# A change to a kernel

A Trainium2 kernel in raw Bass. Each change is traced through the code before it is run; then its result is given, and at the end why.

## The inputs

From the reference program:

~~~python
kernel_name = 'mk_xattn_ffn_d1_seqx_r4_51f25f'
~~~

The reference program's inputs, by name, type and shape:

~~~text
x: float32 [4, 512, 512]
itok_BxS_13_99985: int32 [4, 512]
ctx_2048: float32 [4, 512, 512]
L0_ffn_router_w: float32 [8, 512]
L0_ffn_wg: float32 [8, 512, 512]
L0_ffn_wu: float32 [8, 512, 512]
L0_ffn_wd: float32 [8, 512, 512]
~~~

## The kernel

This version passes the check below. Parts that the changes do not touch are left out, as marked.

~~~python
from contextlib import ExitStack
import concourse.bass as bass
from concourse import mybir
ALU = mybir.AluOpType
ACT = mybir.ActivationFunctionType
X = mybir.AxisListType.X
F32 = mybir.dt.float32
F32R = mybir.dt.float32r
BF16 = mybir.dt.bfloat16
F16 = mybir.dt.float16
I16 = mybir.dt.int16
I32 = mybir.dt.int32
U32 = mybir.dt.uint32
P = 128
N = 2048
D = 512
K = D // P
TILES = N // P
E1, E2 = 4, 8
B1 = TILES + E1 - 1
B2 = TILES + E2 - 1
MATS = 3 * E2
# ... lines 23 to 29 stand in the diff
ROW = D + 8
RSTD, INV, SCALE, NEG, TOKEN = range(D, D + 5)
BEYOND = 1.0e9
EARLY, EARLY_AFTER = 5, 14
FULL = 9
# ... lines 35 to 41 stand in the diff
EXTRA = (21, 22)
ORDER = [m for m in range(MATS) if m not in EXTRA]
ABOVE = 2
assert len(ORDER) == TICKS + ABOVE
SUM_PIECES = 4
EXTRA_CUTS = (0, 704, 1376, 2048)
# ... lines 48 to 54 left out
def moe_program(nc, x_in, tokens_in, ctx_in, router_in, weights_in, out):
    with ExitStack() as whole:
        stack = [whole]
        def sb(name, shape, dt):
            return stack[-1].enter_context(nc.sbuf_tensor(name, shape, dt))
        def sem(name):
            return whole.enter_context(nc.semaphore(name))
        x1_rows = nc.dram_tensor("x1_rows", [SCRATCH_ROWS, ROW], F32).ap()
        bank = [whole.enter_context(nc.psum_tensor(f"bank{i}", [P, D], F32)) for i in range(8)]
        ternary = sb("ternary", [P, MATS * K * D], BF16)
        staged = [sb(f"staged{i}", [P, K * D], F32) for i in range(2)]
        x = [sb(f"x{i}", [P, D], F32) for i in range(RING)]
        hT_hi = sb("hT_hi", [P, D], F32R)
# ... lines 68 to 74 left out
        ident16 = sb("ident16", [P, P], BF16)
        before = sb("before", [P, P], F32)
        before16 = sb("before16", [P, P], BF16)
        from16 = sb("from16", [P, P], BF16)
# ... lines 79 to 84 stand in the diff
        minus_one = sb("minus_one", [P, B2], F32)
        token1 = sb("token1", [P, TILES], F32)
        token1_i = sb("token1_i", [P, TILES], I32)
        token_ids = sb("token_ids", [P, TILES], I32)
        at_least = sb("at_least", [P, (E1 + 1) * TILES], F32)
        member = sb("member", [P, E1 * TILES], F32)
        scan = sb("scan", [P, E1 * TILES], F32)
# ... lines 92 to 98 stand in the diff
        valid = sb("valid", [P, B1], U32)
        pad1 = sb("pad1", [P, B1], F32)
        gather1 = sb("gather1", [P, B1], I32)
        expert1_f = sb("expert1_f", [P, B1], F32)
        expert1 = sb("expert1", [P, B1], I32)
        router = sb("router", [P, K * E2], F32)
        router_sum = sb("router_sum", [P, E2], F32)
        abs_sum = sb("abs_sum", [P, 2 * len(ORDER)], F32)
        dump = sb("dump", [P, K * D // SUM_PIECES], BF16)
# ... lines 108 to 121 left out
        store_at = [sb(f"store_at{i}", [P, 1], I32) for i in range(ROWS)]
# ... lines 123 to 125 left out
        counts, full, taken = sb("counts", [P, E2], F32), sb("full", [P, E2], I32), sb("taken", [P, E2], F32)
        ends = sb("ends", [P, E2], I32)
# ... lines 128 to 138 left out
        base = sb("base", [P, B2], I32)
        bound = sb("bound", [P, E2], I32)
        expert2_f = sb("expert2_f", [P, B2], F32)
        expert2 = sb("expert2", [P, B2], I32)
# ... lines 143 to 149 left out
        with ExitStack() as inner:
            stack.append(inner)
            h = sb("h", [P, D], F32)
            hT_lo = sb("hT_lo", [P, D], F32R)
            ctx_hi = sb("ctx_hi", [P, E1 * K * D], F32R)
            ctx_lo = sb("ctx_lo", [P, E1 * K * D], F32R)
# ... lines 156 to 165 left out
        def spare(matrix, n, dt):
            first = matrix * K * D
            return ternary[:, first:first + n].bitcast(dt)
        row_hot = spare(12, TILES * P, F16).rearrange("p (t r) -> p t r", t=TILES)
        block_hot = spare(13, TILES * B1, F16).rearrange("p (t b) -> p t b", t=TILES)
        ones_wide = spare(14, 2 * E1 * TILES, F32)
        ctx_raw = [spare(16 + 2 * e, 2 * K * D, F32) for e in range(E1)]
        assert EXTRA[1] == MATS - 2
        extra = ctx_raw[E1 - 1]
        def cols_of(slots, col, n=1):
            if slots[0] < EARLY:
                tile, first = staged[slots[0] // 3], slots[0] % 3
            else:
                tile, first = late_rows, slots[0] - EARLY
            if len(slots) == 1:
                return tile[:, first * ROW + col:first * ROW + col + n]
            three = tile[:, first * ROW:(first + len(slots)) * ROW].rearrange("p (s c) -> p s c", c=ROW)
            return three[:, :, col:col + n]
        hT_ps, pT_ps, x1T_ps, y_ps = bank[0], bank[1], bank[2], bank[3]
        a_ps = [bank[4], bank[5]]
        counts_ps, mean_ps, logits_ps = bank[6][:, 0:E2], bank[6], bank[7]
        tT_ps = [bank[i][:, 0:D // 2].bitcast(BF16) for i in (0, 5)]
        g_ps, u_ps = [bank[4], bank[3]], [bank[1], bank[2]]
        rT_ps, d_ps = bank[7][:, 0:D // 2].bitcast(BF16), bank[6]
        router_ps = bank[4][:, 0:E2]
# ... lines 191 to 196 stand in the diff
        router_sum_ready, router_mean_ready, centred = (
            sem(n) for n in ("router_sum_ready", "router_mean_ready", "centred"))
        sorting, sort_pe, placing = sem("sorting"), sem("sort_pe"), sem("placing")
        hot_ready, pool_hot_ready = sem("hot_ready"), sem("pool_hot_ready")
        table_read, sorted1, experts1_ready, tables1_ready, gathering = (
            sem(n) for n in ("table_read", "sorted1", "experts1_ready", "tables1_ready", "gathering"))
        staged_in = [sem(f"staged_in{i}") for i in range(2)]
        abs_ready, mean_ready, w_mean_ready, w_scale_ready = (
            sem(n) for n in ("abs_ready", "mean_ready", "w_mean_ready", "w_scale_ready"))
        dve_part, act_part, cut_ready = sem("dve_part"), sem("act_part"), sem("cut_ready")
        extra_in, extra_abs_ready, extra_total_ready, extra_mean_ready, extra_scale_ready, extra_part = (
            sem(n) for n in ("extra_in", "extra_abs_ready", "extra_total_ready", "extra_mean_ready", "extra_scale_ready",
                             "extra_part"))
        x_in_sem = [sem(f"x_in{i}") for i in range(RING)]
        stats_ready, moments_ready, var_ready, rstd1_ready = (
            sem(n) for n in ("stats_ready", "moments_ready", "var_ready", "rstd1_ready"))
        h_ready, hT_ready, hT_hi_ready, hT_lo_ready = (sem(n) for n in ("h_ready", "hT_ready", "hT_hi_ready", "hT_lo_ready"))
        a_ready, sil_ready, p_ready = (sem(n) for n in ("a_ready", "sil_ready", "p_ready"))
        pT_ready, pT_hi_ready, pT_lo_ready = (sem(n) for n in ("pT_ready", "pT_hi_ready", "pT_lo_ready"))
        y_ready, x1_ready, mean2_ready, norm2 = (sem(n) for n in ("y_ready", "x1_ready", "mean2_ready", "norm2"))
        squares_ready, largest_ready = sem("squares_ready"), sem("largest_ready")
        x1T_ready, x1T_copied, logits_ready = (sem(n) for n in ("x1T_ready", "x1T_copied", "logits_ready"))
        best_ready, choice_ready, onehot_ready = sem("best_ready"), sem("choice_ready"), sem("onehot_ready")
        ranked, index_ready, counted, counts_read = (sem(n) for n in ("ranked", "index_ready", "counted", "counts_read"))
        store_at_ready = sem("store_at_ready")
        row_out = [sem(f"row_out{i}") for i in range(ROWS)]
        filler_out, bound_ready, filled = sem("filler_out"), sem("bound_ready"), sem("filled")
        slots_ready, experts2_ready, blocks_ready = (sem(n) for n in ("slots_ready", "experts2_ready", "blocks_ready"))
        x1_in = [sem(f"x1_in{s}") for s in range(B2)]
        sizes = sem("sizes")
        t8_ready, tT_ready, qT_ready = (sem(n) for n in ("t8_ready", "tT_ready", "qT_ready"))
        g_ready, u_ready, relu_ready, relu2_ready = (sem(n) for n in ("g_ready", "u_ready", "relu_ready", "relu2_ready"))
        prod_ready, amax_ready, inv_ready, r_scale_ready, out_scale_ready = (
            sem(n) for n in ("prod_ready", "amax_ready", "inv_ready", "r_scale_ready", "out_scale_ready"))
        r8_ready, rT_ps_ready, rT_ready = (sem(n) for n in ("r8_ready", "rT_ps_ready", "rT_ready"))
        d_ready, out_ready, out_done = sem("d_ready"), sem("out_ready"), sem("out_done")
        POOL_TILES = TILES * 2 // 7
# ... lines 234 to 239 left out
        def _(sp):
            sp.dma_start(token_ids[:, :], tokens_in).then_inc(token_in, 16)
            sp.dma_start(router[:, :], router_in).then_inc(router_landed, 16)
            def load_context(e):
                sp.dma_start(ctx_raw[e], ctx_in[e]).then_inc(ctx_in_sem[e], 16)
            def load_weights(i):
                if i >= 2:
                    sp.wait_ge(dve_part, i - 1)
                    sp.wait_ge(act_part, i - 1)
                sp.dma_start(staged[i % 2][:, :], weights_in[ORDER[i]]).then_inc(staged_in[i % 2], 16)
            load_context(0)
# ... lines 251 to 256 stand in the diff
                load_weights(i)
                if i == 2:
                    sp.wait_ge(made, 12)
                    sp.dma_start(x1_rows[FILLER_BLOCK:SCRATCH_ROWS], filler[:, :]).then_inc(filler_out, 16)
                if i == FIRST_PIECE[0] + ABOVE:
                    sp.wait_ge(ctx_lo_ready, E1)
                    sp.dma_start(extra, weights_in[EXTRA[0]]).then_inc(extra_in, 16)
                if i == FIRST_PIECE[1] + ABOVE + 1:
                    sp.wait_ge(extra_part, SCALE_PIECES)
                    sp.dma_start(extra, weights_in[EXTRA[1]]).then_inc(extra_in, 16)
            def load(s):
                first = sp.value_load(base[0:1, s:s + 1], min_val=0, max_val=SCRATCH_ROWS - P)
                sp.dma_start(cols_of([s], 0, ROW), x1_rows[bass.ds(first, P)]).then_inc(x1_in[s], 16)
            sp.wait_ge(slots_ready, 1)
            for b in range(EARLY_AFTER - ROWS + 1, EARLY_AFTER + 1):
                sp.wait_ge(row_out[b % ROWS], landed(b))
            for s in range(EARLY):
                if s % 3 == 0:
                    sp.wait_ge(dve_part, len(ORDER) - 1 + s // 3)
                    sp.wait_ge(act_part, len(ORDER) - 1 + s // 3)
                load(s)
            sp.wait_ge(slots_ready, 2)
            for b in range(B1 - ROWS, B1):
                sp.wait_ge(row_out[b % ROWS], landed(b))
            sp.wait_ge(y_ready, B1)
            for s in range(EARLY, FULL):
                load(s)
            sp.wait_ge(bound_ready, 1)
            for e in range(E2):
                last = sp.value_load(bound[0:1, e:e + 1], min_val=0, max_val=FILLER_BLOCK - P)
                sp.dma_start(x1_rows[bass.ds(last, P)], filler[:, :]).then_inc(filled, 16)
            sp.wait_ge(filled, E2 * 16)
            sp.wait_ge(filler_out, 16)
# ... lines 290 to 292 left out
        def _(pool):
            pool.iota(iota_i[:, :], [[1, P]], base=0, channel_multiplier=0).then_inc(made, 1)
            pool.iota(token1_i[:, :], [[P, TILES]], base=1, channel_multiplier=1).then_inc(made, 1)
            pool.memset(ones_wide, 1.0).then_inc(made, 1)
            pool.memset(before[:, :], 0.0).then_inc(made, 1)
            pool.memset(ones[:, :], 1.0).then_inc(made, 1)
# ... lines 299 to 312 left out
            pool.memset(expert_step[:, 2 * E2:], 0.0).then_inc(made, 1)
            pool.memset(offset[:, 0:1], 0.0).then_inc(made, 1)
            pool.memset(run_start[:, 2 * E2:], float(FILLER_BLOCK)).then_inc(made, 1)
# ... lines 316 to 325 stand in the diff
                if b >= RING:
                    pool.wait_ge(x1_ready, b - RING + 1)
                pool.indirect_dma_start(x[b % RING][:, :], None, x_in,
                                        bass.IndirectOffsetOnAxis(ap=gather1[:, b:b + 1], axis=0),
# ... lines 330 to 338 left out
            def quantising(b):
# ... lines 340 to 343 left out
                pool.tensor_scalar(s[:, 2:3], s[:, 1:2], 1e-10 / D, 1e-10 * EPS, ALU.mult, ALU.add).then_inc(norm2, 1)
                pool.tensor_copy(r[:, TOKEN:TOKEN + 1].bitcast(I32), gather1[:, b:b + 1]).then_inc(norm2, 1)
# ... lines 346 to 351 left out
            def store(b):
# ... lines 353 to 358 left out
                pool.tensor_scalar(at[:, :], index_f[b % 2][:, :], pad1[:, b:b + 1], None, ALU.add)\
# ... lines 360 to 365 left out
            pool.wait_ge(sorted1, 1)
            gather(0)
            pool.memset(fence[:, :], 0.0).then_inc(gathering, 1)
# ... lines 369 to 381 left out
            def chained(ins):
                n_sizes[0] += 1
                ins.then_inc(sizes, 1)
                pool.wait_ge(sizes, n_sizes[0])
            def steps_of(slots):
                slots = list(slots)
                few = slice(slots[0], slots[-1] + 1)
# ... lines 389 to 394 left out
            def factors_of(slots):
                few = slice(slots[0], slots[-1] + 1)
# ... lines 397 to 406 left out
            def scatter(b):
                pool.wait_ge(out_ready, b + 1)
                pool.indirect_dma_start(out, bass.IndirectOffsetOnAxis(ap=cols_of([b], TOKEN).bitcast(I32), axis=0),
# ... lines 410 to 427 left out
        def _(act):
            act.preload_act_table(ACT.Silu)
            def high_halves(e):
                act.wait_ge(ctx_in_sem[e], 16)
                nc.scalar.activation(ctx_hi[:, e * K * D:(e + 1) * K * D], ctx_raw[e], ACT.Copy)\
                    .then_inc(ctx_hi_ready, 1)
            def sum_abs(i):
                if i >= len(ORDER):
                    return
                m = ORDER[i]
                if m > EXTRA[1]:
                    act.wait_ge(extra_part, SCALE_PIECES * len(EXTRA))
                act.wait_ge(staged_in[i % 2], 16 * (i // 2 + 1))
                nc.scalar.activation(ternary[:, m * K * D:(m + 1) * K * D], staged[i % 2][:, :], ACT.Abs,
                                     accum_out=abs_sum[:, 2 * i:2 * i + 1]).then_inc(abs_ready, 1)
            def scale_part(i):
                m = ORDER[i]
                act.wait_ge(w_scale_ready, i + 1)
                nc.scalar.activation(ternary[:, m * K * D + DVE_COLS:(m + 1) * K * D].bitcast(I16),
                                     staged[i % 2][:, DVE_COLS:], ACT.Copy, scale=w_scale[:, m:m + 1])\
                    .then_inc(act_part, 1)
            def sum_piece(x, j):
                n = K * D // SUM_PIECES
# ... lines 451 to 456 left out
            def scale_piece(x, j):
                m, first, end = EXTRA[x], EXTRA_CUTS[j], EXTRA_CUTS[j + 1]
# ... lines 459 to 463 left out
                nc.scalar.activation(ternary[:, m * K * D + first:m * K * D + end].bitcast(I16),
                                     extra[:, first:end], ACT.Copy, scale=w_scale[:, m:m + 1])\
# ... lines 466 to 480 left out
            def silu(b):
                if not 0 <= b < B1:
                    return
                act.wait_ge(a_ready, b + 1)
                if b >= 1:
                    act.wait_ge(pT_ready, b)
                nc.scalar.activation(p[:, :], a_ps[b % 2][:, :], ACT.Silu).then_inc(sil_ready, 1)
# ... lines 488 to 494 left out
            def evict_hT(b):
                if not 0 <= b < B1:
                    return
                act.wait_ge(hT_ready, b + 1)
                if b >= 1:
                    act.wait_ge(a_ready, b)
                nc.scalar.activation(hT_hi[:, :], hT_ps[:, :], ACT.Copy).then_inc(hT_hi_ready, 1)
            def evict_tT(b):
# ... lines 503 to 507 left out
                else:
                    act.wait_ge(a_ready, B1)
# ... lines 510 to 534 left out
                nc.scalar.activation(r8[:, :], prod[b % 2][:, :], ACT.Copy, scale=fac[b % 2][:, 2:3])\
                    .then_inc(r8_ready, 1)
            high_halves(0)
            sum_abs(0)
# ... lines 539 to 556 stand in the diff
                evict_pT(t - 1)
                square(t - 2)
                scale_part(t + ABOVE)
                silu(t)
                evict_x1T(t - 2)
                evict_hT(t + 1)
                if t in EXTRA_SCALES:
                    scale_piece(*EXTRA_SCALES[t])
                sum_abs(t + 1 + ABOVE)
# ... lines 566 to 581 left out
        def _(dve):
            chain = sem("chain")
            count = [0]
            def link(ins):
                count[0] += 1
                ins.then_inc(chain, 1)
# ... lines 588 to 594 stand in the diff
            dve.wait_ge(token_in, 16)
            for e in range(1, E1):
                last = dve.tensor_scalar(at_least[:, e * TILES:(e + 1) * TILES], token_ids[:, :],
                                         float(e * ID_STEP), None, ALU.is_ge)
            link(last)
# ... lines 600 to 605 stand in the diff
            link(dve.tensor_reduce(per_expert, m3, X, ALU.add))
            link(dve.tensor_tensor(earlier[:, :], scan[:, :], member[:, :], ALU.subtract))
            dve.sem_inc(sorting, 1)
            dve.wait_ge(router_landed, 16)
            dve.tensor_reduce(router_sum[:, :], router[:, :].rearrange("p (k e) -> p e k", k=K), X,
                              ALU.add).then_inc(router_sum_ready, 1)
            dve.wait_ge(made, 8)
            dve.tensor_copy(ident16[:, :], ident[:, :])
# ... lines 614 to 656 stand in the diff
            dve.tensor_scalar(ebase16[:, :], iota[:, 0:E2], float(CAP // P), None, ALU.mult).then_inc(consts_ready, 1)
            router3 = router[:, :].rearrange("p (k e) -> p k e", k=K)
            dve.wait_ge(router_mean_ready, 1)
# ... lines 660 to 670 stand in the diff
                dve.tensor_scalar(w_mean[:, m:m + 1], mean_ps[:, 64 + 2 * i:65 + 2 * i], 1.0 / (D * D), EPS,
                                  ALU.mult, ALU.max).then_inc(w_mean_ready, 1)
            def scale_of(i):
                m = ORDER[i]
                dve.wait_ge(w_mean_ready, i + 1)
                dve.reciprocal(w_scale[:, m:m + 1], w_mean[:, m:m + 1]).then_inc(w_scale_ready, 1)
            def scale_part(i):
                m = ORDER[i]
                dve.wait_ge(w_scale_ready, i + 1)
                dve.tensor_scalar(ternary[:, m * K * D:m * K * D + DVE_COLS].bitcast(I16),
                                  staged[i % 2][:, 0:DVE_COLS], w_scale[:, m:m + 1], None, ALU.mult)\
                    .then_inc(dve_part, 1)
            def limit(m):
                cols = slice(m * K * D, (m + 1) * K * D)
                dve.tensor_scalar(ternary[:, cols], ternary[:, cols].bitcast(I16), 1.0, -1.0, ALU.min, ALU.max)\
# ... lines 686 to 690 left out
            def extra_total(x, i):
                dve.wait_ge(extra_abs_ready, SUM_PIECES * (x + 1))
                dve.tensor_reduce(abs_sum[:, 2 * i + 1:2 * i + 2], extra_sum[:, SUM_PIECES * x:SUM_PIECES * (x + 1)],
                                  X, ALU.add).then_inc(extra_total_ready, 1)
# ... lines 695 to 705 left out
            def moments_of(b):
                if not 0 <= b < B1:
                    return
                dve.wait_ge(x_in_sem[b % RING], 16 * (b // RING + 1))
                dve.bn_stats(stats[:, :], x[b % RING][:, :]).then_inc(stats_ready, 1)
            def variance(b):
                if not 0 <= b < B1:
                    return
                dve.wait_ge(stats_ready, b + 1)
                dve.bn_aggr(moments[b % 2][:, :], stats[:, :]).then_inc(moments_ready, 1)
                dve.wait_ge(moments_ready, b + 1)
                dve.tensor_scalar(var_eps[b % 2][:, :], moments[b % 2][:, 1:2], EPS, None, ALU.add)\
                    .then_inc(var_ready, 1)
            def normalise(b):
                if not 0 <= b < B1:
                    return
                dve.wait_ge(rstd1_ready, b + 1)
                if b >= 1:
                    dve.wait_ge(hT_ready, b)
                dve.tensor_scalar(h[:, :], x[b % RING][:, :], moments[b % 2][:, 0:1], rstd1[b % 2][:, :],
                                  ALU.subtract, ALU.mult).then_inc(h_ready, 1)
            def hT_rest(b):
                if not 0 <= b < B1:
                    return
                dve.wait_ge(hT_hi_ready, b + 1)
                dve.tensor_tensor(hT_lo[:, :], hT_ps[:, :], hT_hi[:, :].bitcast(F32), ALU.subtract)\
                    .then_inc(hT_lo_ready, 1)
            def gate(b):
                if not 0 <= b < B1:
                    return
                dve.wait_ge(sil_ready, b + 1)
                dve.tensor_tensor(p[:, :], a_ps[b % 2][:, :], p[:, :], ALU.mult).then_inc(p_ready, 1)
            def pT_rest(b):
                if not 0 <= b < B1:
                    return
                dve.wait_ge(pT_hi_ready, b + 1)
                if b >= 1:
                    dve.wait_ge(y_ready, b)
                dve.tensor_tensor(pT_lo[:, :], pT_ps[:, :], pT_hi[:, :].bitcast(F32), ALU.subtract)\
                    .then_inc(pT_lo_ready, 1)
            def residual(b):
# ... lines 747 to 753 left out
                dve.scalar_tensor_tensor(row[b % ROWS][:, 0:D], y_ps[:, :], 1.0, x[b % RING][:, :], ALU.mult,
                                         ALU.add, accum_out=ln2[b % 2][:, 0:1]).then_inc(x1_ready, 1)
# ... lines 756 to 776 left out
            def one_hot(b):
# ... lines 778 to 782 left out
                dve.tensor_scalar(onehot[b % 2][:, :], iota[:, 0:E2], best_at[:, 0:1], valid[:, b:b + 1],
                                  ALU.is_equal, ALU.mult).then_inc(onehot_ready, 1)
# ... lines 785 to 792 left out
            def next_link(ins):
                count[0] += 1
                ins.then_inc(chain, 1)
            def after_links():
                dve.wait_ge(chain, count[0])
            def reached_table(slots, slot, runs, reached, part_of):
                n = len(slots)
                few = slice(slots[0], slots[0] + n)
                wide = [P, n, runs]
# ... lines 802 to 815 left out
                dve.scalar_tensor_tensor(base[:, few], slot[:, few], float(P), slot_base[:, few],
                                         ALU.mult, ALU.add).then_inc(slots_ready, 1)
# ... lines 818 to 825 left out
            def early_slots():
# ... lines 827 to 830 left out
                dve.sem_inc(counts_read, 1)
# ... lines 832 to 854 left out
            def late_slots():
# ... lines 856 to 862 left out
                dve.sem_inc(counts_read, 1)
# ... lines 864 to 867 left out
                dve.tensor_tensor(lengths[:, left], full[:, :], taken[:, :], ALU.subtract)
                dve.tensor_tensor(lengths[:, last], ends[:, :], full[:, :], ALU.subtract)
                next_link(dve.scalar_tensor_tensor(run_start[:, last], full[:, :], float(P), ebase[:, :],
                                                   ALU.mult, ALU.add))
                yield
                after_links()
                next_link(dve.tensor_tensor_scan(slot_ends[:, :], ones[:, 0:RUNS], lengths[:, :], float(EARLY),
                                                 ALU.mult, ALU.add))
                yield
                after_links()
                next_link(dve.tensor_tensor(first_slot[:, :], slot_ends[:, :], lengths[:, :], ALU.subtract))
                yield
                after_links()
                dve.tensor_scalar(slot_of[:, few], iota[:, few], first_slot[:, RUNS - 1:RUNS], None, ALU.min)
                next_link(dve.scalar_tensor_tensor(offset[:, 1:], first_slot[:, :], -float(P), run_start[:, :],
                                                   ALU.mult, ALU.add))
# ... lines 884 to 901 left out
            def by_slot(slots, is_expert, part_of):
                n = len(slots)
                few = slice(slots[0], slots[0] + n)
                wide = [P, n, E2]
# ... lines 906 to 908 left out
                next_link(dve.tensor_tensor(flag, iota[:, None, 0:E2].to_broadcast(wide),
                                            expert2_f[:, few, None].to_broadcast(wide), ALU.is_equal))
                yield
                for mean, by_block in ((gu_mean, gu_block), (gud_mean, gud_block)):
                    after_links()
                    next_link(dve.tensor_tensor(part3, flag, mean[:, None, :].to_broadcast(wide), ALU.mult))
                    yield
                    after_links()
                    next_link(dve.tensor_reduce(by_block[:, few], part3, X, ALU.add))
                    yield
                after_links()
                dve.sem_inc(blocks_ready, 1)
            def quantise(b):
# ... lines 922 to 928 left out
                dve.tensor_scalar(t8[b % 2][:, :], cols_of([b], 0, D), cols_of([b], NEG), cols_of([b], SCALE),
                                  ALU.add, ALU.mult).then_inc(t8_ready, 1)
# ... lines 931 to 958 left out
            def output(b):
                if not 0 <= b < B2:
                    return
                dve.wait_ge(d_ready, b + 1)
                dve.wait_ge(out_scale_ready, b + 1)
# ... lines 964 to 1005 stand in the diff
                residual(t - 2)
                top_logits(t - 3)
                negative_mean(t - 2)
# ... lines 1009 to 1019 left out
                pT_rest(t - 1)
                next(interlude, None)
                normalise(t + 1)
# ... lines 1023 to 1027 left out
                scale_part(t + ABOVE)
                next(interlude, None)
                gate(t)
# ... lines 1031 to 1033 left out
                moments_of(t + 2)
                next(interlude, None)
                hT_rest(t + 1)
                next(interlude, None)
                variance(t + 2)
# ... lines 1039 to 1088 left out
        @block.tensor
        def _(pe):
            pe.wait_ge(made, 6)
            pe.wait_ge(sorting, 1)
# ... lines 1093 to 1099 stand in the diff
            for i in range(TILES - POOL_TILES):
                pe.wait_ge(hot_ready, i + 1)
                last = pe.matmul(bank[6][:, 0:B1], row_hot[:, POOL_TILES + i, :], block_hot[:, POOL_TILES + i, :],
                                 start=(i == 0), stop=(i == TILES - POOL_TILES - 1))
                if i < POOL_TILES:
                    pe.wait_ge(pool_hot_ready, i + 1)
                    pe.matmul(bank[6][:, 0:B1], row_hot[:, i, :], block_hot[:, i, :], start=False, stop=False)
            last.then_inc(sort_pe, 1)
            pe.wait_ge(table_read, 1)
            pe.wait_ge(consts_ready, 1)
            pe.matmul(counts_ps, ones16[:, :], ebase16[:, :], start=True, stop=True)
            def transpose1(ps, src):
# ... lines 1112 to 1120 stand in the diff
                                         start=(n == 0 and k == 0), stop=(n == 2 and k == K - 1))
                return last
            expert_of = {}
            def load_expert(b):
                if 0 <= b < B1:
                    expert_of[b] = pe.value_load(expert1[0:1, b:b + 1], min_val=0, max_val=E1 - 1)
            def sum_mean(i):
                t = i - ABOVE
                n = 2 if t in EXTRA_MEAN else 1
                pe.wait_ge(abs_ready, i + 1)
                if n == 2:
                    pe.wait_ge(extra_total_ready, EXTRA_MEAN[t] + 1)
                if i >= 1:
                    pe.wait_ge(w_mean_ready, i)
                pe.matmul(mean_ps[:, 64 + 2 * i:64 + 2 * i + n], ones[:, :], abs_sum[:, 2 * i:2 * i + n],
                          start=False, stop=True, skip_group_check=True).then_inc(mean_ready, 1)
            def transpose_h(b):
                if not 0 <= b < B1:
                    return
                pe.wait_ge(h_ready, b + 1)
                if b >= 1:
                    pe.wait_ge(hT_lo_ready, b)
                transpose1(hT_ps, h).then_inc(hT_ready, 1)
# ... lines 1144 to 1159 stand in the diff
                pe.wait_ge(p_ready, b + 1)
                if b >= 1:
                    pe.wait_ge(pT_lo_ready, b)
                transpose1(pT_ps, p).then_inc(pT_ready, 1)
            def second_product(b):
# ... lines 1165 to 1169 left out
                product1(y_ps, pT_hi, pT_lo, expert_of[b]).then_inc(y_ready, 1)
# ... lines 1171 to 1177 left out
            def logits(b):
# ... lines 1179 to 1183 left out
                for k in range(K):
                    last = pe.matmul(logits_ps[:, 0:E2], x1T[:, k * P:(k + 1) * P],
                                     router[:, k * E2:(k + 1) * E2], start=(k == 0), stop=(k == K - 1))
# ... lines 1187 to 1201 left out
            def transpose2(ps, src):
                for k in range(K):
                    last = pe.transpose(ps[:, k * P:(k + 1) * P], src[:, k * P:(k + 1) * P].bitcast(BF16),
                                        ident16[:, :])
                return last
            def product2(ps, left, e, kind):
                for k in range(K):
                    last = pe.matmul(ps[:, :], left[:, k * P:(k + 1) * P],
                                     ternary[:, bass.ds(e * (3 * K * D) + (kind * K + k) * D, D)],
                                     start=(k == 0), stop=(k == K - 1))
# ... lines 1212 to 1219 left out
            def transpose_q(b):
# ... lines 1221 to 1225 left out
                else:
                    pe.wait_ge(*((hT_lo_ready, B1), (p_ready, B1 - 1))[b])
# ... lines 1228 to 1259 left out
            def down_product(b):
# ... lines 1261 to 1265 left out
                elif b < B2 - 3:
                    pe.wait_ge(out_ready, b)
                elif b == B2 - 3:
                    pe.wait_ge(qT_ready, B2 - 1)
                elif b == B2 - 2:
                    pe.wait_ge(relu_ready, B2 - 1)
                else:
                    pe.wait_ge(prod_ready, B2 - 1)
                product2(down_bank(b), rT[b % 2], ffn_expert[b], 2).then_inc(d_ready, 1)
            def warm_up(n):
# ... lines 1276 to 1284 stand in the diff
            transpose_h(0)
            warm_up(WARM_UP[2])
# ... lines 1287 to 1299 stand in the diff
                first_product(t)
                load_expert(t + 1)
                rank(t - 3)
                transpose_x1(t - 2)
# ... lines 1304 to 1336 left out
def kernel(x, itok_BxS_13_99985, ctx_2048, L0_ffn_router_w, L0_ffn_wg, L0_ffn_wu, L0_ffn_wd):
# ... lines 1338 to 1340 left out
    def chunked(w):
        n = w.shape[0]
        w = w.transpose(0, 2, 1).reshape(n, K, P, w.shape[1])
        return np.ascontiguousarray(w.transpose(0, 2, 1, 3).reshape(n, P, -1))
    wg, wu, wd = (np.asarray(w) for w in (L0_ffn_wg, L0_ffn_wu, L0_ffn_wd))
    arrays = {
        "x_rows": np.ascontiguousarray(np.asarray(x).reshape(N, D)),
        "token_ids_in": np.ascontiguousarray(np.asarray(itok_BxS_13_99985).reshape(TILES, P).T),
# ... lines 1349 to 1359 left out
~~~

## The check

Each version is built for the chip and then run in the instruction-level simulator with its race detector on. The run must end, and the outputs must be finite and agree with the reference within bounds. A version can fail by a data race, a semaphore race, a deadlock, NaN or inf, wrong values, a read of memory that it has not written, or a refusal by the build. The simulator fills memory that was never written with NaN and refuses most reads of bytes that still belong to an earlier tile.

## Change 1, to the kernel above

~~~diff
--- before.py
+++ after.py
@@ -23,7 +23,6 @@
 ID_STEP = 25000 // E1
 EPS = 1e-5
 QMAX = 127.0
-MAGIC = 12582912.0
 CAP = N + P
 FILLER_BLOCK = E2 * CAP
 SCRATCH_ROWS = FILLER_BLOCK + P
@@ -35,7 +34,7 @@
 RUNS = 2 * E2 + 1
 DVE_COLS = 512
 RING, ROWS = 4, 3
-WARM_UP = (4, 8, 4)
+WARM_UP = (4, 3, 4)
 TICKS, STEPS = B1 + 1, B2 + 5
 SIZES = 7
 GROUPS = [range(0, 3), range(3, EARLY), range(EARLY, FULL), range(9, 11), range(11, 15), range(15, 19), range(19, B2)]
@@ -79,6 +78,7 @@
         ones = sb("ones", [P, P], F32)
         ones16 = sb("ones16", [P, P], BF16)
         iota_i = sb("iota_i", [P, P], I32)
+        part_of_block = iota_i[:, :].bitcast(F32)
         iota = sb("iota", [P, P], F32)
         iota16 = sb("iota16", [P, P], F16)
         half_powers = sb("half_powers", [P, 2], F32)
@@ -92,7 +92,7 @@
         earlier = sb("earlier", [P, E1 * TILES], F32)
         placed = sb("placed", [P, E1 * TILES], F32)
         place = sb("place", [P, TILES], F32)
-        place_block = sb("place_block", [P, TILES], F32)
+        place_block = sb("place_block", [P, TILES], I32)
         place_row = sb("place_row", [P, TILES], F32)
         small = sb("small", [P, 7, E1], F32)
         started1 = sb("started1", [P, B1 * (E1 - 1)], F32)
@@ -191,6 +191,7 @@
         def down_bank(b):
             return {B2 - 3: bank[5], B2 - 2: g_ps[1], B2 - 1: u_ps[1]}.get(b, d_ps)
         made, token_in, router_landed = sem("made"), sem("token_in"), sem("router_landed")
+        iota_read, part_made = sem("iota_read"), sem("part_made")
         consts_ready = sem("consts_ready")
         ctx_in_sem = [sem(f"ctx_in{e}") for e in range(E1)]
         ctx_hi_ready, ctx_lo_ready = sem("ctx_hi_ready"), sem("ctx_lo_ready")
@@ -251,6 +252,7 @@
             load_weights(0)
             load_context(1)
             load_weights(1)
+            sp.wait_ge(gathering, 1)
             load_context(2)
             load_context(3)
             for i in range(2, len(ORDER)):
@@ -316,10 +318,12 @@
             pool.memset(lengths[:, 2 * E2:], 0.0).then_inc(made, 1)
             for r in row:
                 pool.memset(r[:, TOKEN + 1:], 0.0).then_inc(made, 1)
+            pool.wait_ge(iota_read, 1)
+            pool.memset(part_of_block, 1.0 / P).then_inc(part_made, 1)
             pool.wait_ge(placing, 1)
             for t in range(POOL_TILES):
-                pool.tensor_scalar(row_hot[:, t, :], iota16[:, :], place_row[:, t:t + 1], None, ALU.is_equal)\
-                    .then_inc(pool_hot_ready, 1)
+                pool.tensor_scalar(row_hot[:, t, :], iota16[:, :], place_row[:, t:t + 1], token1[:, t:t + 1],
+                                   ALU.is_equal, ALU.mult).then_inc(pool_hot_ready, 1)
             def gather(b):
                 if not 0 <= b < B1:
                     return
@@ -539,18 +543,18 @@
             high_halves(1)
             sum_abs(1)
             scale_part(0)
+            evict_hT(0)
+            scale_part(1)
             high_halves(2)
-            scale_part(1)
-            evict_hT(0)
-            high_halves(3)
-            sum_abs(2)
             silu(0)
             evict_hT(1)
+            sum_abs(2)
             evict_pT(0)
+            high_halves(3)
             scale_part(2)
-            sum_abs(3)
             silu(1)
             evict_hT(2)
+            sum_abs(3)
             scale_part(3)
             sum_abs(4)
             for t in range(2, TICKS):
@@ -588,7 +592,7 @@
                 dve.wait_ge(chain, count[0])
             dve.wait_ge(made, 2)
             dve.tensor_copy(iota[:, :], iota_i[:, :])
-            dve.tensor_copy(iota16[:, :], iota_i[:, :])
+            dve.tensor_copy(iota16[:, :], iota_i[:, :]).then_inc(iota_read, 1)
             dve.tensor_copy(token1[:, :], token1_i[:, :])
             dve.memset(at_least[:, 0:TILES], 1.0)
             dve.memset(at_least[:, E1 * TILES:], 0.0)
@@ -600,6 +604,7 @@
             link(dve.tensor_tensor(member[:, :], at_least[:, 0:E1 * TILES], at_least[:, TILES:], ALU.subtract))
             m3 = member[:, :].rearrange("p (e t) -> p e t", e=E1)
             blocks, blocks_sum, excess, excess_sum, start, lift, per_expert = (small[:, i, :] for i in range(7))
+            blocks = blocks.bitcast(I32)
             count_ps = bank[7][:, 256:256 + E1]
             dve.wait_ge(made, 3)
             dve.tensor_tensor_scan(scan[:, :], ones_wide, member[:, :], 0.0, ALU.mult, ALU.add)
@@ -614,43 +619,41 @@
             dve.tensor_copy(before16[:, :], before[:, :])
             dve.tensor_scalar(ebase[:, :], iota[:, 0:E2], float(CAP), None, ALU.mult)
             dve.wait_ge(sort_pe, 1)
-            link(dve.tensor_scalar(blocks, count_ps, 1.0 / P, 0.5 - 0.5 / P, ALU.mult, ALU.add))
-            link(dve.tensor_scalar(blocks, blocks, MAGIC, MAGIC, ALU.add, ALU.subtract))
-            link(dve.scalar_tensor_tensor(excess, blocks, float(P), count_ps, ALU.mult, ALU.subtract))
+            link(dve.tensor_scalar(blocks, count_ps, 1.0 / P, 0.5 - 0.5 / P, ALU.max, ALU.add))
+            link(dve.tensor_tensor(excess, blocks, count_ps, ALU.subtract))
             link(dve.tensor_tensor_scan(excess_sum, ones[:, 0:E1], excess, 0.0, ALU.mult, ALU.add))
             link(dve.tensor_tensor(lift, excess_sum, excess, ALU.subtract))
             wide = [P, E1, TILES]
             rank3 = bank[7][:, 0:E1 * TILES].rearrange("p (e t) -> p e t", e=E1)
             placed3 = placed[:, :].rearrange("p (e t) -> p e t", e=E1)
-            link(dve.tensor_tensor(placed3, rank3, small[:, 5, :, None].to_broadcast(wide), ALU.add))
+            link(dve.scalar_tensor_tensor(placed3, small[:, 5, :, None].to_broadcast(wide), float(P), rank3,
+                                          ALU.mult, ALU.add))
             link(dve.tensor_tensor(placed3, placed3, m3, ALU.mult))
             link(dve.tensor_reduce(place[:, :], placed[:, :].rearrange("p (e t) -> p t e", e=E1), X, ALU.add))
             link(dve.tensor_scalar(place_block[:, :], place[:, :], 1.0 / P, 0.5 / P - 0.5, ALU.mult, ALU.add))
-            link(dve.tensor_scalar(place_block[:, :], place_block[:, :], MAGIC, MAGIC, ALU.add, ALU.subtract))
             dve.scalar_tensor_tensor(place_row[:, :], place_block[:, :], -float(P), place[:, :], ALU.mult, ALU.add)\
                 .then_inc(placing, 1)
             wide = [P, TILES, B1]
-            link(dve.tensor_tensor(block_hot, iota[:, None, 0:B1].to_broadcast(wide),
-                                   place_block[:, :, None].to_broadcast(wide), ALU.is_equal))
-            dve.tensor_tensor(block_hot, block_hot, token1[:, :, None].to_broadcast(wide), ALU.mult)
+            dve.tensor_tensor(block_hot, iota[:, None, 0:B1].to_broadcast(wide),
+                              place_block[:, :, None].to_broadcast(wide), ALU.is_equal)
             dve.wait_ge(placing, 1)
             for t in range(POOL_TILES, TILES):
-                dve.tensor_scalar(row_hot[:, t, :], iota16[:, :], place_row[:, t:t + 1], None, ALU.is_equal)\
-                    .then_inc(hot_ready, 1)
+                dve.tensor_scalar(row_hot[:, t, :], iota16[:, :], place_row[:, t:t + 1], token1[:, t:t + 1],
+                                  ALU.is_equal, ALU.mult).then_inc(hot_ready, 1)
             link(dve.tensor_tensor_scan(blocks_sum, ones[:, 0:E1], blocks, 0.0, ALU.mult, ALU.add))
             link(dve.tensor_tensor(start, blocks_sum, blocks, ALU.subtract))
+            table_ps = bank[6][:, 0:B1]
+            dve.wait_ge(sort_pe, 2)
+            link(dve.tensor_scalar(pad1[:, :], table_ps, 0.0, None, ALU.is_equal))
+            dve.scalar_tensor_tensor(gather1[:, :], table_ps, -1.0, pad1[:, :], ALU.add, ALU.add).then_inc(sorted1, 1)
             wide = [P, B1, E1 - 1]
             started13 = started1[:, :].rearrange("p (b e) -> p b e", b=B1)
             link(dve.tensor_tensor(started13, iota[:, 0:B1, None].to_broadcast(wide),
                                    small[:, 4:5, 1:].to_broadcast(wide), ALU.is_ge))
             link(dve.tensor_reduce(expert1_f[:, :], started13, X, ALU.add))
             dve.tensor_copy(expert1[:, :], expert1_f[:, :]).then_inc(experts1_ready, 1)
-            table_ps = bank[6][:, 0:B1]
-            dve.wait_ge(sort_pe, 2)
-            link(dve.tensor_scalar(pad1[:, :], table_ps, 0.0, None, ALU.is_equal))
-            link(dve.scalar_tensor_tensor(gather1[:, :], table_ps, -1.0, pad1[:, :], ALU.add, ALU.add))
-            dve.sem_inc(sorted1, 1)
             dve.tensor_scalar(valid[:, :], table_ps, 0.0, None, ALU.is_gt).then_inc(table_read, 1)
+            dve.wait_ge(sorted1, 1)
             dve.tensor_scalar(pad1[:, :], pad1[:, :], BEYOND, None, ALU.mult).then_inc(tables1_ready, 1)
             dve.tensor_copy(ones16[:, :], ones[:, :])
             dve.tensor_scalar(from16[:, :], before[:, :], -1.0, 1.0, ALU.mult, ALU.add)
@@ -660,11 +663,15 @@
             link(dve.tensor_scalar(router_sum[:, :], router_ps, 1.0 / D, None, ALU.mult))
             dve.tensor_tensor(router3, router3, router_sum[:, None, :].to_broadcast([P, K, E2]),
                               ALU.subtract).then_inc(centred, 1)
-            def low_halves(e):
-                cols = slice(e * K * D, (e + 1) * K * D)
-                dve.wait_ge(ctx_hi_ready, e + 1)
-                dve.tensor_tensor(ctx_lo[:, cols], ctx_raw[e], ctx_hi[:, cols].bitcast(F32),
-                                  ALU.subtract).then_inc(ctx_lo_ready, 1)
+            def low_half(e, part):
+                first = part * K * D // 2
+                cols = slice(e * K * D + first, e * K * D + first + K * D // 2)
+                if part == 0:
+                    dve.wait_ge(ctx_hi_ready, e + 1)
+                ins = dve.tensor_tensor(ctx_lo[:, cols], ctx_raw[e][:, first:first + K * D // 2],
+                                        ctx_hi[:, cols].bitcast(F32), ALU.subtract)
+                if part == 1:
+                    ins.then_inc(ctx_lo_ready, 1)
             def mean_of(i):
                 m = ORDER[i]
                 dve.wait_ge(mean_ready, i + 1)
@@ -964,42 +971,46 @@
                 dve.scalar_tensor_tensor(cols_of([b], 0, D), down_bank(b)[:, :], out_scale[:, b:b + 1],
                                          cols_of([b], 0, D), ALU.mult, ALU.add).then_inc(out_ready, 1)
             dve.wait_ge(gathering, 1)
+            low_half(0, 0)
+            moments_of(0)
+            variance(0)
             mean_of(0)
             scale_of(0)
-            low_halves(0)
             scale_part(0)
-            moments_of(0)
-            variance(0)
+            normalise(0)
             mean_of(1)
             scale_of(1)
-            normalise(0)
+            low_half(0, 1)
+            hT_rest(0)
             moments_of(1)
             variance(1)
             scale_part(1)
-            hT_rest(0)
             normalise(1)
+            low_half(1, 0)
+            gate(0)
             cut(0)
-            low_halves(1)
-            gate(0)
             hT_rest(1)
+            low_half(1, 1)
+            pT_rest(0)
+            moments_of(2)
+            variance(2)
             mean_of(2)
             scale_of(2)
-            moments_of(2)
-            variance(2)
-            pT_rest(0)
+            scale_part(2)
             normalise(2)
-            scale_part(2)
+            low_half(2, 0)
+            gate(1)
             cut(1)
-            low_halves(2)
-            gate(1)
+            low_half(2, 1)
+            hT_rest(2)
             mean_of(3)
             scale_of(3)
             moments_of(3)
-            hT_rest(2)
             variance(3)
             scale_part(3)
+            low_half(3, 0)
             cut(2)
-            low_halves(3)
+            low_half(3, 1)
             early = early_slots()
             for t in range(2, TICKS):
                 interlude = early if t == EARLY_AFTER + 4 else iter(())
@@ -1093,7 +1104,8 @@
             width = E1 * TILES
             pe.matmul(bank[7][:, 0:width], before[:, :], member[:, :], start=True, stop=False)
             pe.matmul(bank[7][:, 0:width], ones[:, :], earlier[:, :], start=False, stop=True)
-            pe.matmul(bank[7][:, 256:256 + E1], ones[:, :], small[:, 6, :], start=True,
+            pe.wait_ge(part_made, 1)
+            pe.matmul(bank[7][:, 256:256 + E1], part_of_block, small[:, 6, :], start=True,
                       stop=True).then_inc(sort_pe, 1)
             pe.wait_ge(router_sum_ready, 1)
             pe.matmul(router_ps, ones[:, :], router_sum[:, :], start=True, stop=True).then_inc(router_mean_ready, 1)
@@ -1112,9 +1124,13 @@
                 for k in range(K):
                     last = pe.transpose(ps[:, k * P:(k + 1) * P], src[:, k * P:(k + 1) * P], ident[:, :])
                 return last
-            def product1(ps, hi, lo, e):
+            def product1(ps, hi, lo, e, first=False):
                 pairs = [(hi, ctx_hi), (hi, ctx_lo), (lo, ctx_hi)]
                 for n, (left, right) in enumerate(pairs):
+                    if first and n == 1:
+                        pe.wait_ge(ctx_lo_ready, 1)
+                    if first and n == 2:
+                        pe.wait_ge(hT_lo_ready, 1)
                     for k in range(K):
                         last = pe.matmul(ps[:, :], left[:, k * P:(k + 1) * P],
                                          right[:, bass.ds(e * (K * D) + k * D, D)],
@@ -1144,16 +1160,17 @@
             def first_product(b):
                 if not 0 <= b < B1:
                     return
-                pe.wait_ge(hT_lo_ready, b + 1)
+                if b == 0:
+                    pe.wait_ge(hT_hi_ready, 1)
+                    pe.wait_ge(ctx_hi_ready, 1)
+                    pe.wait_ge(centred, 1)
+                else:
+                    pe.wait_ge(hT_lo_ready, b + 1)
                 if b >= 2:
                     pe.wait_ge(p_ready, b - 1)
-                if b == 0:
-                    pe.wait_ge(centred, 1)
-                if b < 5:
-                    pe.wait_ge(ctx_lo_ready, expert_of[b] + 1)
-                elif b == 5:
-                    pe.wait_ge(ctx_lo_ready, E1)
-                product1(a_ps[b % 2], hT_hi, hT_lo, expert_of[b]).then_inc(a_ready, 1)
+                if 1 <= b < E1:
+                    pe.wait_ge(ctx_lo_ready, b + 1)
+                product1(a_ps[b % 2], hT_hi, hT_lo, expert_of[b], b == 0).then_inc(a_ready, 1)
             def transpose_p(b):
                 if not 0 <= b < B1:
                     return
@@ -1276,9 +1293,9 @@
                 for _ in range(n):
                     pe.matmul(bank[3][:, :], iota16[:, :], iota16[:, None, :].to_broadcast([P, K, P]),
                               start=True, stop=True)
+            sum_mean(0)
             pe.wait_ge(experts1_ready, 1)
             load_expert(0)
-            sum_mean(0)
             warm_up(WARM_UP[0])
             sum_mean(1)
             warm_up(WARM_UP[1])
@@ -1287,13 +1304,13 @@
             first_product(0)
             load_expert(1)
             transpose_h(1)
+            transpose_p(0)
             sum_mean(2)
-            transpose_p(0)
             first_product(1)
             load_expert(2)
-            sum_mean(3)
             transpose_h(2)
             second_product(0)
+            sum_mean(3)
             for t in range(2, TICKS):
                 transpose_p(t - 1)
                 sum_mean(t + ABOVE)
~~~

### Trace

1. Hunks in order:
- `MAGIC` goes, and `WARM_UP` becomes (4, 3, 4).
- `part_of_block` is an F32 view of `iota_i`; `place_block` becomes I32.
- Semaphores `iota_read` and `part_made` are added.
- SP waits for `gathering` before contexts 2 and 3.
- Pool fills `part_of_block`, and `row_hot` is multiplied by `token1`.
- The ACT prologue is reordered.
- DVE increments `iota_read`. `blocks` is an I32 view, the sort arithmetic is in block units, `block_hot` loses its token factor, and `sorted1` moves earlier.
- `low_halves` is split in two, and the DVE prologue is reordered.
- PE multiplies by `part_of_block`, `product1` gains inner waits, `first_product` waits differ, and the PE prologue is reordered.

2. Does the memset of `part_of_block` destroy `iota_i` too early? DVE runs two copies of `iota_i`, and the second does `.then_inc(iota_read, 1)`. DVE is a strict FIFO, so the first copy reads ahead of it. Pool does `pool.wait_ge(iota_read, 1)`, fills 128 x 128 with 1/128, and increments `part_made`; PE waits for that before its matmul. Every byte PE reads is written under that view. DVE reaches the copies after `made` 2, which Pool raises with its first two iotas, so there is no circle. No other reader of `iota_i` is printed.

3. Is the new block count right? The PSUM value is count/128, exact in fp32 because 1/128 is a power of two. `blocks` is max(c/128, 1/128) + 0.49609375, written as I32. Count 128 gives 1.496, hence 1; count 129 gives 1.504, hence 2; count 0 gives 0.504, hence 1. This needs rounding to nearest on conversion. The passing `scale_part` writes scaled weights straight to I16 and then clamps them to -1..1, so the kernel already needs that conversion to round. An empty expert now owns one block: counts (2048, 0, 0, 0) give 16+3 = 19 = `B1`, so the table still fits.

4. Are the units consistent afterwards? `excess` = blocks - count/128, `lift` is its exclusive sum, and `placed3` = lift*128 + rank. `small[:, 5]` is `lift`. Only one operand there is PSUM, `rank3`, which respects the one-PSUM-input limit. `place_block` for place 0 is -0.496, hence 0; for 127 it is 0.496, hence 0; for 128 it is 0.504, hence 1. `place_row` reads the I32 tensor after a `link`. The Trainium skill says DVE converts integer inputs, exactly below 2^24, so mixed F32 and I32 operands keep these values.

5. Does moving the token number lose precision? `row_hot` is F16 and holds up to 2048, which F16 represents exactly. `block_hot` is 0 or 1, so the product is the token number as before. The pointer scalars `place_row` and `token1` are both F32. On Pool, `placing` comes after the linked DVE sequence, hence after `token1`. The DVE `block_hot` write precedes every `hot_ready` increment on the same queue, and PE waits `hot_ready` i+1 before matmul i and `pool_hot_ready` for the Pool tiles.

6. Is `table_ps` in bank 6 read while PE overwrites it? The reads are `pad1`, `gather1` and then `valid`, the last with `table_read`. PE waits `table_read` and `consts_ready` before the counts matmul, so `sum_mean(0)`, now ahead of `experts1_ready`, still follows all three. `gather1` follows a linked `pad1`, and the in-place scaling of `pad1` follows `dve.wait_ge(sorted1, 1)`. Pool waits the same semaphore before `gather(0)`. Closed.

7. Can SP stall on `gathering`? Weights 0 and 1 and contexts 0 and 1 are already issued. `gathering` comes from Pool after `sorted1`, which rests on tokens, the router load and the sort matmuls. None needs context 2 or weights 2.

8. Is `first_product(0)` safe with fewer waits at entry? It waits `hT_hi_ready` 1, `ctx_hi_ready` 1 and `centred`; the last covers DVE's read of `router_ps` in bank 4. The second pair waits `ctx_lo_ready` 1, the third `hT_lo_ready` 1. The expert of block 0 must be 0: `start[1]` is at least 1 by step 3, so it is.

9. Does `ctx_lo_ready` b+1 cover block b? With one block at least per expert, `start[e]` >= e, so block b has an expert at most b. Blocks 1, 2, 3 wait for 2, 3, 4. Block 4 and later follow block 3 on PE, so all four halves are ready. In `low_half`, only part 1 increments, and part 0 precedes it in the DVE FIFO. DVE's subtraction follows the high half, so this also orders `ctx_hi`.

10. Prologue run, opening. DVE: `low_half(0,0)`, moments, mean 0, scale 0, normalise 0, mean 1. PE: mean 0, mean 1 (needs `w_mean_ready` 1), `transpose_h(0)`. ACT: abs 0, abs 1, scale 0, `evict_hT(0)`. Then DVE `low_half(0,1)` and `hT_rest(0)` let PE raise `a_ready` 1. `normalise(1)` needs `hT_ready` 1, met.

11. Prologue run, middle. ACT scale 1, high half 2, `silu(0)`; DVE `gate(0)`; PE `transpose_h(1)` after `hT_lo_ready` 1; ACT `evict_hT(1)`; DVE `hT_rest(1)` and `low_half(1,1)`. PE `transpose_p(0)` has `p_ready` 1; `sum_mean(2)` needs ACT's abs 2, fed by load 2 once both parts 0 are done. ACT `evict_pT(0)` lets DVE do `pT_rest(0)`. No circle.

12. Prologue run, end. DVE mean 2, scale 2 and `normalise(2)` precede `gate(1)`, which needs `silu(1)`; ACT reaches it after scale 2, with `a_ready` 2 and `pT_ready` 1. PE then does `transpose_h(2)`, `second_product(0)` and `sum_mean(3)`. ACT does `evict_hT(2)` and abs 3 before that mean, while DVE has passed `hT_rest(2)`. DVE mean 3 then releases ACT scale 3; load 4 follows `dve_part` 3 and `act_part` 3. `low_half(3,1)` raises the count to 4 before the loop. The exact waits of `cut` and `evict_pT` stand in left-out, unchanged lines.

13. Are there PSUM conflicts from the new order? Bank 0: ACT, then DVE on `hT_hi_ready`, then PE on `hT_lo_ready`. Bank 6: each `sum_mean(i)` waits `w_mean_ready` i. Bank 4 at block 2 waits `p_ready` 1. All stay ordered.

14. The riskiest new access is `first_product` reading `ctx_lo` by a fixed bound; it closes by `pe.wait_ge(ctx_lo_ready, b + 1)` together with `ALU.max` making every expert own a block. What remains is unseen uses of `MAGIC` or `iota_i` and the builder's view of mixed dtypes. The forecast is a pass.

Verdict before the run: it passes the check (chance of passing: 83 in 100).

### Result

The version passed the check. It also gave the right result on a Trainium2 chip.

## Why change 1 passed

A near version deadlocked:

~~~text
DeadlockException: Deadlock detected!
simulate(): machine quiescent with 14 timeline(s) still parked — deadlock:
  Core 0: PE waits for ACT, ACT waits for PE.
  Core 0: PE is stuck at I-3715 (EventSemaphore, just before kernel.py:1145): abs_ready (Sem125) is 3 and must be >= 4. ACT I-1358 (Activation, kernel.py:441) would add 1, but comes 2 instructions after I-1355, where ACT is stuck; 18 more instructions would add to it.
  Core 0: ACT is stuck at I-1355 (EventSemaphore, just before kernel.py:501): hT_ready (Sem147) is 2 and must be >= 3. PE I-3722 (Matmult, kernel.py:1119) w
~~~

From that version to this one (the hunks that bear on the fault; 11 others are left out):

~~~diff
--- before.py
+++ after.py
@@ -1301,11 +1305,11 @@
             load_expert(1)
             transpose_h(1)
+            transpose_p(0)
             sum_mean(2)
-            transpose_p(0)
             first_product(1)
             load_expert(2)
-            sum_mean(3)
             transpose_h(2)
             second_product(0)
+            sum_mean(3)
             for t in range(2, TICKS):
                 transpose_p(t - 1)
~~~

The tightest place is the reordered prologue. ACT now runs `evict_hT(2)` before `sum_abs(3)`. `evict_hT(2)` waits `hT_ready` 3, which only PE's `transpose_h(2)` raises. `sum_mean(3)` waits `abs_ready` 4, which `sum_abs(3)` supplies. So PE has to issue `transpose_h(2)` before `sum_mean(3)`. The new code puts `sum_mean(3)` after `transpose_h(2)` and `second_product(0)`.

The near version kept `sum_mean(3)` ahead of `transpose_h(2)`. Its message shows the cycle: PE stuck with `abs_ready` at 3 of 4, ACT stuck with `hT_ready` at 2 of 3, and the Activation that would add the fourth `abs_ready` standing 2 instructions after ACT's stuck wait I-1355.

The original passing kernel had that PE order too. Its ACT order protected it, because `sum_abs(3)` stood before `silu(1)` and `evict_hT(2)`. The rule comes from the code and the message: each queue stops at its own unmet wait, so the two orders must agree.

The arithmetic holds separately. `ALU.max` gives every expert at least one block, so `ctx_lo_ready` b + 1 covers blocks 1 to 3, and 16 + 3 = 19 = `B1`.

The trace in hindsight. The forecast was right. Step 12 decided it: it places `transpose_h(2)` and `second_product(0)` before `sum_mean(3)`, with `evict_hT(2)` and abs 3 on ACT between, the order that avoids the cycle the near version met. Step 14 ranks the `ctx_lo` bound as riskiest, while the near run failed in the prologue order; the bound itself is closed by steps 3 and 9. Step 12 rested on left-out waits of `cut` and `evict_pT`, and step 3 inferred rounding to nearest from `scale_part`. The pass settles that no wait there closes a cycle and that the conversions gave right results, on the simulator and on the chip, for these inputs.

To carry over. When work is reordered on two engines that wait on each other, list both orders side by side and check that each wait's producer does not stand behind a wait that the waiting engine's later work must satisfy, here `sum_mean(3)` and `transpose_h(2)` against `evict_hT(2)` and `sum_abs(3)`.
